# A change to a kernel

A Trainium2 kernel in Tile. Each change is traced through the code before it is run; then its result is given, and at the end why.

## The inputs

From the reference program:

~~~python
kernel_name = 'mk_conv_seq_d2_conv_nchw96_679cf8'
~~~

The reference program's inputs, by name, type and shape:

~~~text
x: float32 [32, 96, 56, 56]
L0_conv_conv_w: float32 [96, 1, 7, 7]
L0_conv_conv_b: float32 [96]
L0_conv_ln_g: float32 [96]
L0_conv_ln_b: float32 [96]
L0_conv_w1: float32 [96, 384]
L0_conv_b1: float32 [384]
L0_conv_w2: float32 [384, 96]
L0_conv_b2: float32 [96]
L0_conv_layer_scale: float32 [96, 1, 1]
L1_conv_conv_w: float32 [96, 1, 5, 5]
L1_conv_conv_b: float32 [96]
L1_conv_x_proj_w: float32 [14, 96]
L1_conv_dt_w: float32 [96, 6]
L1_conv_dt_b: float32 [96]
L1_conv_A_logs: float32 [96, 4]
L1_conv_Ds: float32 [96]
~~~

## The kernel

This version passes the check below.

~~~python
from contextlib import ExitStack
import concourse.bass as bass
import concourse.tile as tile
from concourse import mybir
from concourse._compat import with_exitstack
from concourse.masks import make_identity
F32 = mybir.dt.float32
AF = mybir.ActivationFunctionType
ALU = mybir.AluOpType
PSUM = bass.MemoryType.PSUM
DRAM = bass.MemoryType.DRAM
B, C, H, W = 32, 96, 56, 56
B2, BI = 2, 16
ROWS = B2 * H
COLS = BI * W
HALF = COLS // 2
L = H * W
F = 4 * C
N, R = 4, 6
K1, K2 = 7, 5
WP = 2 * H - 1
CH = 784
NCH = L // CH
BK = CH // 2
LN_EPS = 1e-5
EPS = 1e-9
DG = C // 3
NG = 3
@with_exitstack
def convnext_then_scan_kernel(
    ctx: ExitStack,
    tc: tile.TileContext,
    x: bass.AP,
    c1w: bass.AP,
    c1b: bass.AP,
    ln_g: bass.AP,
    ln_b: bass.AP,
    w1: bass.AP,
    b1: bass.AP,
    w2: bass.AP,
    b2: bass.AP,
    ls: bass.AP,
    c2w: bass.AP,
    c2b: bass.AP,
    xp: bass.AP,
    xpT: bass.AP,
    dtwT: bass.AP,
    dtb: bass.AP,
    alog: bass.AP,
    ds: bass.AP,
    out: bass.AP,
):
    nc = tc.nc
    const = ctx.enter_context(tc.tile_pool(name="const", bufs=1))
    dram = ctx.enter_context(tc.tile_pool(name="dram", bufs=1, space=DRAM))
    conv1_d = dram.tile([C, ROWS, COLS], F32, name="conv1_d")
    block_d = dram.tile([C, ROWS, COLS], F32, name="block_d")
    conv2_d = dram.tile([C, ROWS, COLS], F32, name="conv2_d")
    rstd_d = dram.tile([ROWS, COLS], F32, name="rstd_d")
    taps1_d = dram.tile([C, WP * K1], F32, name="taps1_d")
    taps2_d = dram.tile([C, WP * K2], F32, name="taps2_d")
    def column(src, n, name):
        t = const.tile([n, 1], F32, name=name)
        nc.sync.dma_start(t, src.rearrange("(p o) -> p o", o=1))
        return t
    def across(src, parts, n, name):
        t = const.tile([parts, n], F32, name=name)
        nc.sync.dma_start(t, src.rearrange("(o n) -> o n", o=1).to_broadcast([parts, n]))
        return t
    ident = const.tile([128, 128], F32, name="ident")
    make_identity(nc, ident)
    eps_t = const.tile([128, 1], F32, name="eps_t")
    nc.gpsimd.memset(eps_t, LN_EPS)
    lift_t = const.tile([128, 2], F32, name="lift_t")
    nc.gpsimd.memset(lift_t[:, 0:1], -EPS)
    nc.gpsimd.memset(lift_t[:, 1:2], EPS)
    c1b_t = across(c1b, ROWS, C, "c1b_t")
    c2b_t = across(c2b, ROWS, C, "c2b_t")
    g_t = column(ln_g, C, "g_t")
    lnb_t = column(ln_b, C, "lnb_t")
    b2_t = column(b2, C, "b2_t")
    ls_t = column(ls, C, "ls_t")
    ls_b = across(ls, 128, C, "ls_b")
    dtb_t = column(dtb, C, "dtb_t")
    ds_t = column(ds, C, "ds_t")
    w1_t = const.tile([C, F], F32, name="w1_t")
    nc.sync.dma_start(w1_t, w1)
    b1_t = const.tile([128, 3], F32, name="b1_t")
    nc.sync.dma_start(b1_t, b1.rearrange("(f p) -> p f", p=128))
    w2_t = const.tile([128, 3, C], F32, name="w2_t")
    nc.sync.dma_start(w2_t, w2.rearrange("(f p) c -> p f c", p=128))
    xp_t = const.tile([R, C], F32, name="xp_t")
    nc.sync.dma_start(xp_t, xp[:R, :])
    xpT_t = const.tile([C, R + 2 * N], F32, name="xpT_t")
    nc.sync.dma_start(xpT_t, xpT)
    dtwT_t = const.tile([R, C], F32, name="dtwT_t")
    nc.sync.dma_start(dtwT_t, dtwT)
    a_t = const.tile([128, NG], F32, name="a_t")
    for n in range(N):
        nc.sync.dma_start(
            a_t[n * DG : (n + 1) * DG, :],
            alog[n * C : (n + 1) * C].rearrange("(g p) -> p g", p=DG),
        )
    w1c_t = const.tile([C, F], F32, name="w1c_t")
    b1p_t = const.tile([128, 3], F32, name="b1p_t")
    b2p_t = const.tile([C, 1], F32, name="b2p_t")
    wd_t = const.tile([C, C], F32, name="wd_t")
    bcw_t = const.tile([C, 32], F32, name="bcw_t")
    pick_t = const.tile([128, 128], F32, name="pick_t")
    sel_t = const.tile([128, DG], F32, name="sel_t")
    dsm_t = const.tile([C, C], F32, name="dsm_t")
    with tc.tile_pool(name="prep", bufs=1) as prep, tc.tile_pool(
        name="prep_ps", bufs=1, space=PSUM
    ) as prep_ps:
        for taps_d, cw, k, flip in ((taps1_d, c1w, K1, False), (taps2_d, c2w, K2, True)):
            kt = prep.tile([C, k * k], F32, name=f"kt{k}")
            nc.sync.dma_start(kt, cw)
            pad = prep.tile([C, WP * k], F32, name=f"pad{k}")
            nc.vector.memset(pad, 0.0)
            at = (H - 1 - k // 2) * k
            if flip:
                for i in range(k):
                    j = k - 1 - i
                    nc.vector.tensor_copy(
                        pad[:, at + i * k : at + (i + 1) * k], kt[:, j * k : (j + 1) * k]
                    )
            else:
                nc.vector.tensor_copy(pad[:, at : at + k * k], kt)
            nc.sync.dma_start(taps_d, pad)
        cen = prep.tile([C, C], F32, name="cen")
        nc.vector.tensor_scalar(cen, ident[:C, :C], -1.0 / C, None, ALU.add)
        w1g = prep.tile([C, F], F32, name="w1g")
        nc.vector.tensor_scalar(w1g, w1_t, g_t, None, ALU.mult)
        ps = prep_ps.tile([C, 512], F32, name="ps_w1")
        nc.tensor.matmul(ps[:, :F], lhsT=cen, rhs=w1g, start=True, stop=True)
        nc.vector.tensor_copy(w1c_t, ps[:, :F])
        ps = prep_ps.tile([128, 512], F32, name="ps_b1")
        for f in range(3):
            nc.tensor.matmul(
                ps[:, f : f + 1], lhsT=w1_t[:, f * 128 : (f + 1) * 128], rhs=lnb_t,
                start=True, stop=True,
            )
        nc.vector.tensor_add(b1p_t, ps[:, :3], b1_t)
        for f in range(3):
            nc.vector.tensor_mul(w2_t[:, f, :], w2_t[:, f, :], ls_b)
        nc.vector.tensor_mul(b2p_t, b2_t, ls_t)
        ps = prep_ps.tile([C, 512], F32, name="ps_wd")
        nc.tensor.matmul(ps[:, :C], lhsT=xp_t, rhs=dtwT_t, start=True, stop=True)
        nc.vector.tensor_copy(wd_t, ps[:, :C])
        nc.vector.memset(bcw_t, 0.0)
        nc.vector.tensor_copy(bcw_t[:, : 2 * N], xpT_t[:, R:])
        nc.vector.memset(pick_t, 0.0)
        for k in range(4):
            rows = slice(32 * k, 32 * k + 2 * N)
            for n in range(N):
                at = 32 * k + (k // 2) * N + n
                nc.vector.tensor_copy(
                    pick_t[rows, n * DG : (n + 1) * DG],
                    ident[rows, at : at + 1].to_broadcast([2 * N, DG]),
                )
        for n in range(N):
            rows = slice(n * DG, (n + 1) * DG)
            nc.vector.tensor_copy(sel_t[rows], ident[rows, rows])
        nc.vector.tensor_scalar(dsm_t, ident[:C, :C], ds_t, None, ALU.mult)
        nc.scalar.activation(a_t, a_t, AF.Exp)
        nc.vector.tensor_scalar(a_t, a_t, -1.0, None, ALU.mult)
    def convolve(src, taps_d, k, pool, psum, wts, c, load):
        wt = wts[c % len(wts)]
        for j in range(B2):
            rows = slice(j * H, (j + 1) * H)
            taps = bass.AP(taps_d.tensor, taps_d.offset + c * WP * k, [[k, H], [1, H * k]])
            load.dma_start(
                wt[rows, j * H * k : (j + 1) * H * k],
                taps,
            )
        xt = pool.tile([ROWS, COLS], F32, name=f"xt{k}_{c}", tag="xt")
        nc.sync.dma_start(xt, src[c])
        xv = xt.rearrange("p (b w) -> p b w", w=W)
        wv = wt.rearrange("p (m k) -> p m k", k=k)
        ps = psum.tile([ROWS, 2, 512], F32, name=f"ps{k}_{c}", tag="ps")
        mid = k // 2
        order = [mid] + [i for i in range(k) if i != mid]
        for i, kw in enumerate(order):
            dx = kw - mid
            lo, hi = max(0, -dx), W - max(0, dx)
            for s in range(2):
                pv = ps[:, s, :HALF].rearrange("p (b w) -> p b w", w=W)
                nc.tensor.matmul(
                    pv[:, :, lo:hi],
                    lhsT=wv[:, :, kw],
                    rhs=xv[:, s * (BI // 2) : (s + 1) * (BI // 2), lo + dx : hi + dx],
                    start=(i == 0),
                    stop=(i == k - 1),
                )
        return ps
    def two(t):
        return t.rearrange("p (s q) -> p s q", s=2)
    with tc.tile_pool(name="c1", bufs=3) as pool, tc.tile_pool(
        name="c1k", bufs=1
    ) as keep, tc.tile_pool(name="c1_ps", bufs=4, space=PSUM) as psum:
        wts = [keep.tile([ROWS, ROWS * K1], F32, name=f"wt1_{i}") for i in range(3)]
        for t in wts:
            nc.vector.memset(t, 0.0)
        first = keep.tile([ROWS, COLS], F32, name="first")
        acc1 = keep.tile([ROWS, COLS], F32, name="acc1")
        acc2 = keep.tile([ROWS, COLS], F32, name="acc2")
        nc.vector.memset(acc1, 0.0)
        nc.vector.memset(acc2, 0.0)
        for c in range(C):
            ps = convolve(x, taps1_d, K1, pool, psum, wts, c, nc.sync)
            ht = first if c == 0 else pool.tile([ROWS, COLS], F32, name=f"ht_{c}", tag="ht")
            nc.scalar.activation(
                two(ht), ps[:, :, :HALF], AF.Identity, bias=c1b_t[:, c : c + 1], scale=1.0
            )
            nc.gpsimd.dma_start(conv1_d[c], ht)
            if c:
                dt = pool.tile([ROWS, COLS], F32, name=f"dt_{c}", tag="dt")
                nc.vector.tensor_sub(dt, ht, first)
                nc.vector.tensor_add(acc1, acc1, dt)
                nc.scalar.activation(dt, dt, AF.Square)
                nc.vector.tensor_add(acc2, acc2, dt)
        sq = keep.tile([ROWS, COLS], F32, name="sq")
        nc.vector.tensor_mul(sq, acc1, acc1)
        nc.vector.scalar_tensor_tensor(
            acc2, in0=sq, scalar=-1.0 / C, in1=acc2, op0=ALU.mult, op1=ALU.add
        )
        nc.vector.tensor_scalar(acc2, acc2, 1.0 / C, 0.0, ALU.mult, ALU.max)
        nc.scalar.activation(acc2, acc2, AF.Sqrt, bias=eps_t[:ROWS], scale=1.0)
        nc.vector.reciprocal(acc1, acc2)
        nc.sync.dma_start(rstd_d, acc1)
    with tc.tile_pool(name="mlp", bufs=3) as pool, tc.tile_pool(
        name="mlp_h", bufs=3, space=PSUM
    ) as ps_h, tc.tile_pool(name="mlp_o", bufs=1, space=PSUM) as ps_o:
        for row in range(ROWS):
            j, m = divmod(row, H)
            xrow = j * H + H - 1 - m
            ht = pool.tile([C, COLS], F32, name=f"h_{row}", tag="h")
            nc.sync.dma_start(ht, conv1_d[:, row, :])
            rt = pool.tile([C, COLS], F32, name=f"r_{row}", tag="r")
            nc.sync.dma_start(rt, rstd_d[row : row + 1, :].to_broadcast([C, COLS]))
            xt = pool.tile([C, COLS], F32, name=f"x_{row}", tag="x")
            nc.sync.dma_start(xt, x[:, xrow, :])
            nc.vector.tensor_mul(ht, ht, rt)
            gs = []
            for f in range(3):
                ph = ps_h.tile([128, 2, 512], F32, name=f"ph_{row}_{f}", tag="ph")
                for s in range(2):
                    nc.tensor.matmul(
                        ph[:, s, :HALF],
                        lhsT=w1c_t[:, f * 128 : (f + 1) * 128],
                        rhs=ht[:, s * HALF : (s + 1) * HALF],
                        start=True,
                        stop=True,
                    )
                gt = pool.tile([128, COLS], F32, name=f"g_{row}_{f}", tag="g", bufs=6)
                nc.scalar.activation(
                    two(gt), ph[:, :, :HALF], AF.Gelu, bias=b1p_t[:, f : f + 1], scale=1.0
                )
                gs.append(gt)
            po = ps_o.tile([C, 2, 512], F32, name=f"po_{row}", tag="po")
            for f in range(3):
                for s in range(2):
                    nc.tensor.matmul(
                        po[:, s, :HALF],
                        lhsT=w2_t[:, f, :],
                        rhs=gs[f][:, s * HALF : (s + 1) * HALF],
                        start=(f == 0),
                        stop=(f == 2),
                    )
            ot = pool.tile([C, COLS], F32, name=f"o_{row}", tag="o")
            nc.vector.scalar_tensor_tensor(
                two(ot), in0=po[:, :, :HALF], scalar=b2p_t, in1=two(xt), op0=ALU.add, op1=ALU.add
            )
            nc.gpsimd.dma_start(block_d[:, row, :], ot)
    with tc.tile_pool(name="c2", bufs=3) as pool, tc.tile_pool(
        name="c2k", bufs=1
    ) as keep, tc.tile_pool(name="c2_ps", bufs=4, space=PSUM) as psum:
        wts = [keep.tile([ROWS, ROWS * K2], F32, name=f"wt2_{i}") for i in range(3)]
        for t in wts:
            nc.vector.memset(t, 0.0)
        for c in range(C):
            ps = convolve(block_d, taps2_d, K2, pool, psum, wts, c, nc.sync)
            st = pool.tile([ROWS, COLS], F32, name=f"st_{c}", tag="st")
            nc.scalar.activation(
                two(st), ps[:, :, :HALF], AF.Silu, bias=c2b_t[:, c : c + 1], scale=1.0
            )
            nc.gpsimd.dma_start(conv2_d[c], st)
    with tc.tile_pool(name="sc", bufs=2) as pool, tc.tile_pool(
        name="sc_k", bufs=1, space=PSUM
    ) as ps_k, tc.tile_pool(name="sc_ps", bufs=2, space=PSUM) as ps_bc, tc.tile_pool(
        name="sc_y", bufs=1, space=PSUM
    ) as ps_y:
        pv = ps_k.tile([128, 1024], F32, name="pv")
        nc.vector.memset(pv, 0.0)
        zero = pv[:, 1023:1024].to_broadcast([128, CH])
        run = pv[:, :CH]
        xts: dict = {}
        dus: dict = {}
        bcs: dict = {}
        bns: dict = {}
        reps: dict = {}
        ready: dict = {}
        pys: dict = {}
        carry: dict = {}
        def load(b):
            if b >= B:
                return
            j, i = divmod(b, BI)
            xt = pool.tile([C, L], F32, name=f"xs_{b}", tag="xs", bufs=3)
            nc.sync.dma_start(
                xt.rearrange("p (h w) -> p h w", w=W),
                conv2_d[:, j * H : (j + 1) * H, i * W : (i + 1) * W],
            )
            xts[b] = xt
        def product(ps, wt, xt, start=True, stop=True):
            for s in range(2):
                nc.tensor.matmul(
                    ps[:, s, :BK], lhsT=wt, rhs=xt[:, s * BK : (s + 1) * BK],
                    start=start, stop=stop,
                )
        def deltas(b):
            if b >= B:
                return
            xt = xts[b]
            for q in range(NCH):
                xq = xt[:, q * CH : (q + 1) * CH]
                pz = ps_bc.tile([128, 2, 512], F32, name=f"pz_{b}_{q}", tag="bc")
                product(pz[:C], wd_t, xq)
                du = pool.tile([C, 2, CH], F32, name=f"du_{b}_{q}", tag="du", bufs=6)
                o, z = two(du[:, 0, :]), pz[:C, :, :BK]
                nc.scalar.activation(o, z, AF.Softplus, bias=dtb_t, scale=1.0)
                nc.gpsimd.tensor_mul(du[:, 1, :], du[:, 0, :], xq)
                dus[b, q] = du
            for q in range(NCH):
                pn = ps_bc.tile([128, 2, 512], F32, name=f"pn_{b}_{q}", tag="bc")
                for k in range(4):
                    at = q * CH + (k % 2) * BK
                    nc.tensor.matmul(
                        pn[32 * k : 32 * k + 32, 0, :BK], lhsT=bcw_t, rhs=xt[:, at : at + BK],
                        start=True, stop=True, tile_position=(0, 32 * k),
                    )
                bn = pool.tile([128, BK], F32, name=f"bn_{b}_{q}", tag="bn", bufs=6)
                nc.scalar.copy(bn, pn[:, 0, :BK])
                bns[b, q] = bn
        def spread(b, q):
            du, bn = dus.pop((b, q)), bns.pop((b, q))
            pk = [
                ps_bc.tile([128, 2, 512], F32, name=f"pk_{b}_{q}_{k}", tag="bc") for k in range(2)
            ]
            for k in range(4):
                rows = slice(32 * k, 32 * k + 2 * N)
                nc.tensor.matmul(
                    pk[k // 2][:, k % 2, :BK], lhsT=pick_t[rows], rhs=bn[rows],
                    start=True, stop=True, tile_position=(32 * k, 0),
                )
            bc = pool.tile([128, 2, CH], F32, name=f"bc_{b}_{q}", tag="bc")
            for k in range(2):
                nc.scalar.copy(two(bc[:, k, :]), pk[k][:, :, :BK])
            bcs[b, q] = bc
            for g in range(NG):
                rep = pool.tile([128, 2, CH], F32, name=f"rep_{b}_{q}_{g}", tag=f"rep{g}")
                for n in range(N):
                    nc.sync.dma_start(
                        rep[n * DG : (n + 1) * DG], du[g * DG : (g + 1) * DG]
                    )
                reps[b, q, g] = rep
        def decays(b, q, g):
            if q == NCH:
                b, q = b + 1, 0
            if b >= B:
                return
            if g == 0:
                spread(b, q)
            rep = reps.pop((b, q, g))
            da = pool.tile([128, CH], F32, name=f"da_{b}_{q}_{g}", tag="da", bufs=5)
            nc.scalar.activation(da, rep[:, 0, :], AF.Exp, scale=a_t[:, g : g + 1])
            nc.scalar.activation(da, da, AF.Relu, bias=lift_t[:, 0:1], scale=1.0)
            nc.scalar.activation(da, da, AF.Identity, bias=lift_t[:, 1:2], scale=1.0)
            ut = pool.tile([128, CH], F32, name=f"u_{b}_{q}_{g}", tag="u", bufs=4)
            nc.gpsimd.tensor_mul(ut, rep[:, 1, :], bcs[b, q][:, 0, :])
            ready[b, q, g] = da, ut
        def scan(b, q, g):
            if g == 0:
                py = ps_y.tile([C, 2, 512], F32, name=f"py_{b}_{q}", tag="py")
                product(py, dsm_t, xts[b][:, q * CH : (q + 1) * CH], stop=False)
                pys[b, q] = py
            py = pys[b, q]
            da, ut = ready.pop((b, q, g))
            nc.vector.tensor_tensor_scan(
                run, da, zero, carry["p", g] if q else 1.0 / EPS, ALU.mult, ALU.add
            )
            if q < NCH - 1:
                cp = pool.tile([128, 1], F32, name=f"cp_{b}_{q}_{g}", tag=f"cp{g}")
                nc.vector.tensor_copy(cp, run[:, CH - 1 : CH])
                carry["p", g] = cp
            nc.vector.scalar_tensor_tensor(
                run, in0=run, scalar=1.0, in1=ut, op0=ALU.min, op1=ALU.mult
            )
            ht = pool.tile([128, CH], F32, name=f"hs_{b}_{q}_{g}", tag="hs", bufs=5)
            nc.vector.tensor_tensor_scan(
                ht, da, run, carry["h", g] if q else 0.0, ALU.mult, ALU.add
            )
            carry["h", g] = ht[:, CH - 1 : CH]
            hc = pool.tile([128, CH], F32, name=f"hc_{b}_{q}_{g}", tag="hc", bufs=3)
            nc.gpsimd.tensor_mul(hc, ht, bcs[b, q][:, 1, :])
            for s in range(2):
                nc.tensor.matmul(
                    py[g * DG : (g + 1) * DG, s, :BK], lhsT=sel_t,
                    rhs=hc[:, s * BK : (s + 1) * BK], start=False, stop=True,
                    tile_position=(0, g * DG),
                )
            if g == NG - 1:
                yt = pool.tile([C, CH], F32, name=f"y_{b}_{q}", tag="y")
                nc.scalar.copy(two(yt), py[:, :, :BK])
                nc.sync.dma_start(out[b, :, q * CH : (q + 1) * CH], yt)
        load(0)
        load(1)
        deltas(0)
        for g in range(NG):
            decays(0, 0, g)
        for b in range(B):
            load(b + 2)
            for q in range(NCH):
                if q == 2:
                    deltas(b + 1)
                for g in range(NG):
                    decays(b, q + 1, g)
                    scan(b, q, g)
def kernel(**inputs):
    import numpy as np
    import concourse.bacc as bacc
    from concourse.bass_utils import run_bass_kernel_spmd
    v = {k: np.asarray(a) for k, a in inputs.items()}
    laid = {
        "x": v["x"].reshape(B2, BI, C, H, W).transpose(2, 0, 3, 1, 4).reshape(C, ROWS, COLS),
        "c1w": v["L0_conv_conv_w"].reshape(C, K1 * K1),
        "c1b": v["L0_conv_conv_b"],
        "ln_g": v["L0_conv_ln_g"],
        "ln_b": v["L0_conv_ln_b"],
        "w1": v["L0_conv_w1"],
        "b1": v["L0_conv_b1"],
        "w2": v["L0_conv_w2"],
        "b2": v["L0_conv_b2"],
        "ls": v["L0_conv_layer_scale"].reshape(C),
        "c2w": v["L1_conv_conv_w"].reshape(C, K2 * K2),
        "c2b": v["L1_conv_conv_b"],
        "xp": v["L1_conv_x_proj_w"],
        "xpT": v["L1_conv_x_proj_w"].T,
        "dtwT": v["L1_conv_dt_w"].T,
        "dtb": v["L1_conv_dt_b"],
        "alog": v["L1_conv_A_logs"].T.reshape(N * C),
        "ds": v["L1_conv_Ds"],
    }
    nc = bacc.Bacc("TRN2", target_bir_lowering=False, num_devices=1)
    arrays, args = {}, []
    for name, a in laid.items():
        a = np.ascontiguousarray(a)
        arrays[f"in_{name}_dram"] = a
        args.append(
            nc.dram_tensor(
                f"in_{name}_dram", a.shape, mybir.dt.from_np(a.dtype), kind="ExternalInput"
            ).ap()
        )
    args.append(nc.dram_tensor("out_0_dram", (B, C, L), F32, kind="ExternalOutput").ap())
    with tile.TileContext(nc) as tc:
        convnext_then_scan_kernel(tc, *args)
    r = run_bass_kernel_spmd(nc, [arrays], core_ids=[0])
    return r.results[0]["out_0_dram"].reshape(B, C, H, W)
~~~

## The check

Each version is built for the chip and then run in the instruction-level simulator with its race detector on. The run must end, and the outputs must be finite and agree with the reference within bounds. A version can fail by a data race, a semaphore race, a deadlock, NaN or inf, wrong values, a read of memory that it has not written, or a refusal by the build. The simulator fills memory that was never written with NaN and refuses most reads of bytes that still belong to an earlier tile. Tile gives a tile its slot at its first write; tiles of one tag take their slots in the order in which the code first writes them, while other ready work may be reordered; a deadlock over slots is found when the kernel is built.

## Change 1, to the kernel above

~~~diff
--- before.py
+++ after.py
@@ -290,142 +290,172 @@
     ) as ps_k, tc.tile_pool(name="sc_ps", bufs=2, space=PSUM) as ps_bc, tc.tile_pool(
         name="sc_y", bufs=1, space=PSUM
     ) as ps_y:
+        pin = tc.keep_in_program_order
         pv = ps_k.tile([128, 1024], F32, name="pv")
         nc.vector.memset(pv, 0.0)
         zero = pv[:, 1023:1024].to_broadcast([128, CH])
         run = pv[:, :CH]
+        steps = B * NCH
+        units = steps * NG
         xts: dict = {}
         dus: dict = {}
-        bcs: dict = {}
         bns: dict = {}
+        bts: dict = {}
+        cts: dict = {}
         reps: dict = {}
         ready: dict = {}
+        done: dict = {}
         pys: dict = {}
         carry: dict = {}
         def load(b):
-            if b >= B:
-                return
             j, i = divmod(b, BI)
             xt = pool.tile([C, L], F32, name=f"xs_{b}", tag="xs", bufs=3)
-            nc.sync.dma_start(
+            pin(nc.sync.dma_start(
                 xt.rearrange("p (h w) -> p h w", w=W),
                 conv2_d[:, j * H : (j + 1) * H, i * W : (i + 1) * W],
-            )
+            ))
             xts[b] = xt
+        def tokens(k):
+            b, q = divmod(k, NCH)
+            return xts[b][:, q * CH : (q + 1) * CH]
         def product(ps, wt, xt, start=True, stop=True):
             for s in range(2):
-                nc.tensor.matmul(
+                pin(nc.tensor.matmul(
                     ps[:, s, :BK], lhsT=wt, rhs=xt[:, s * BK : (s + 1) * BK],
                     start=start, stop=stop,
-                )
-        def deltas(b):
-            if b >= B:
-                return
-            xt = xts[b]
-            for q in range(NCH):
-                xq = xt[:, q * CH : (q + 1) * CH]
-                pz = ps_bc.tile([128, 2, 512], F32, name=f"pz_{b}_{q}", tag="bc")
-                product(pz[:C], wd_t, xq)
-                du = pool.tile([C, 2, CH], F32, name=f"du_{b}_{q}", tag="du", bufs=6)
-                o, z = two(du[:, 0, :]), pz[:C, :, :BK]
-                nc.scalar.activation(o, z, AF.Softplus, bias=dtb_t, scale=1.0)
-                nc.gpsimd.tensor_mul(du[:, 1, :], du[:, 0, :], xq)
-                dus[b, q] = du
-            for q in range(NCH):
-                pn = ps_bc.tile([128, 2, 512], F32, name=f"pn_{b}_{q}", tag="bc")
-                for k in range(4):
-                    at = q * CH + (k % 2) * BK
-                    nc.tensor.matmul(
-                        pn[32 * k : 32 * k + 32, 0, :BK], lhsT=bcw_t, rhs=xt[:, at : at + BK],
-                        start=True, stop=True, tile_position=(0, 32 * k),
-                    )
-                bn = pool.tile([128, BK], F32, name=f"bn_{b}_{q}", tag="bn", bufs=6)
-                nc.scalar.copy(bn, pn[:, 0, :BK])
-                bns[b, q] = bn
-        def spread(b, q):
-            du, bn = dus.pop((b, q)), bns.pop((b, q))
-            pk = [
-                ps_bc.tile([128, 2, 512], F32, name=f"pk_{b}_{q}_{k}", tag="bc") for k in range(2)
-            ]
-            for k in range(4):
-                rows = slice(32 * k, 32 * k + 2 * N)
-                nc.tensor.matmul(
-                    pk[k // 2][:, k % 2, :BK], lhsT=pick_t[rows], rhs=bn[rows],
-                    start=True, stop=True, tile_position=(32 * k, 0),
-                )
-            bc = pool.tile([128, 2, CH], F32, name=f"bc_{b}_{q}", tag="bc")
-            for k in range(2):
-                nc.scalar.copy(two(bc[:, k, :]), pk[k][:, :, :BK])
-            bcs[b, q] = bc
-            for g in range(NG):
-                rep = pool.tile([128, 2, CH], F32, name=f"rep_{b}_{q}_{g}", tag=f"rep{g}")
-                for n in range(N):
-                    nc.sync.dma_start(
-                        rep[n * DG : (n + 1) * DG], du[g * DG : (g + 1) * DG]
-                    )
-                reps[b, q, g] = rep
-        def decays(b, q, g):
-            if q == NCH:
-                b, q = b + 1, 0
-            if b >= B:
-                return
+                ))
+        def delta(k):
+            pz = ps_bc.tile([128, 2, 512], F32, name=f"pz_{k}", tag="bc")
+            product(pz[:C], wd_t, tokens(k))
+            du = pool.tile([C, 2, CH], F32, name=f"du_{k}", tag="du", bufs=5)
+            o, z = two(du[:, 0, :]), pz[:C, :, :BK]
+            pin(nc.scalar.activation(o, z, AF.Softplus, bias=dtb_t, scale=1.0))
+            dus[k] = du
+        def rows_bc(k):
+            pn = ps_bc.tile([128, 2, 512], F32, name=f"pn_{k}", tag="bc")
+            for i in range(4):
+                at = (i % 2) * BK
+                pin(nc.tensor.matmul(
+                    pn[32 * i : 32 * i + 32, 0, :BK], lhsT=bcw_t, rhs=tokens(k)[:, at : at + BK],
+                    start=True, stop=True, tile_position=(0, 32 * i),
+                ))
+            bn = pool.tile([128, BK], F32, name=f"bn_{k}", tag="bn", bufs=5)
+            pin(nc.scalar.copy(bn, pn[:, 0, :BK]))
+            bns[k] = bn
+        def delta_x(k):
+            pin(nc.gpsimd.tensor_mul(dus[k][:, 1, :], dus[k][:, 0, :], tokens(k)))
+        def spread_bc(k):
+            bn = bns.pop(k)
+            pk = [ps_bc.tile([128, 2, 512], F32, name=f"pk_{k}_{i}", tag="bc") for i in range(2)]
+            for i in range(4):
+                rows = slice(32 * i, 32 * i + 2 * N)
+                pin(nc.tensor.matmul(
+                    pk[i // 2][:, i % 2, :BK], lhsT=pick_t[rows], rhs=bn[rows],
+                    start=True, stop=True, tile_position=(32 * i, 0),
+                ))
+            bt = pool.tile([128, CH], F32, name=f"bt_{k}", tag="bt", bufs=2)
+            ct = pool.tile([128, CH], F32, name=f"ct_{k}", tag="ct", bufs=3)
+            pin(nc.scalar.copy(two(bt), pk[0][:, :, :BK]))
+            pin(nc.scalar.copy(two(ct), pk[1][:, :, :BK]))
+            bts[k], cts[k] = bt, ct
+        def spread_du(i):
+            k, g = divmod(i, NG)
+            rep = pool.tile([128, 2, CH], F32, name=f"rep_{i}", tag="rep", bufs=4)
+            for n in range(N):
+                pin(nc.sync.dma_start(
+                    rep[n * DG : (n + 1) * DG], dus[k][g * DG : (g + 1) * DG]
+                ))
+            reps[i] = rep
+        def decay(i):
+            k, g = divmod(i, NG)
+            da = pool.tile([128, CH], F32, name=f"da_{i}", tag="da", bufs=5)
+            pin(nc.scalar.activation(da, reps[i][:, 0, :], AF.Exp, scale=a_t[:, g : g + 1]))
+            pin(nc.scalar.activation(da, da, AF.Relu, bias=lift_t[:, 0:1], scale=1.0))
+            pin(nc.scalar.activation(da, da, AF.Identity, bias=lift_t[:, 1:2], scale=1.0))
+            ready[i] = da
+        def drive(i):
+            ut = pool.tile([128, CH], F32, name=f"u_{i}", tag="u", bufs=5)
+            pin(nc.gpsimd.tensor_mul(ut, reps.pop(i)[:, 1, :], bts[i // NG]))
+            ready[i] = ready[i], ut
+        def scan(i):
+            k, g = divmod(i, NG)
+            q = k % NCH
+            da, ut = ready.pop(i)
+            pin(nc.vector.tensor_tensor_scan(
+                run, da, zero, carry["p", g] if q else 1.0 / EPS, ALU.mult, ALU.add
+            ))
+            if q < NCH - 1:
+                cp = pool.tile([128, 1], F32, name=f"cp_{i}", tag=f"cp{g}")
+                pin(nc.vector.tensor_copy(cp, run[:, CH - 1 : CH]))
+                carry["p", g] = cp
+            pin(nc.vector.scalar_tensor_tensor(
+                run, in0=run, scalar=1.0, in1=ut, op0=ALU.min, op1=ALU.mult
+            ))
+            ht = pool.tile([128, CH], F32, name=f"hs_{i}", tag="hs", bufs=5)
+            pin(nc.vector.tensor_tensor_scan(
+                ht, da, run, carry["h", g] if q else 0.0, ALU.mult, ALU.add
+            ))
+            carry["h", g] = ht[:, CH - 1 : CH]
+            done[i] = ht
+        def weigh(i):
+            hc = pool.tile([128, CH], F32, name=f"hc_{i}", tag="hc", bufs=3)
+            pin(nc.gpsimd.tensor_mul(hc, done.pop(i), cts[i // NG]))
+            done[i] = hc
+        def gather(i):
+            k, g = divmod(i, NG)
             if g == 0:
-                spread(b, q)
-            rep = reps.pop((b, q, g))
-            da = pool.tile([128, CH], F32, name=f"da_{b}_{q}_{g}", tag="da", bufs=5)
-            nc.scalar.activation(da, rep[:, 0, :], AF.Exp, scale=a_t[:, g : g + 1])
-            nc.scalar.activation(da, da, AF.Relu, bias=lift_t[:, 0:1], scale=1.0)
-            nc.scalar.activation(da, da, AF.Identity, bias=lift_t[:, 1:2], scale=1.0)
-            ut = pool.tile([128, CH], F32, name=f"u_{b}_{q}_{g}", tag="u", bufs=4)
-            nc.gpsimd.tensor_mul(ut, rep[:, 1, :], bcs[b, q][:, 0, :])
-            ready[b, q, g] = da, ut
-        def scan(b, q, g):
-            if g == 0:
-                py = ps_y.tile([C, 2, 512], F32, name=f"py_{b}_{q}", tag="py")
-                product(py, dsm_t, xts[b][:, q * CH : (q + 1) * CH], stop=False)
-                pys[b, q] = py
-            py = pys[b, q]
-            da, ut = ready.pop((b, q, g))
-            nc.vector.tensor_tensor_scan(
-                run, da, zero, carry["p", g] if q else 1.0 / EPS, ALU.mult, ALU.add
-            )
-            if q < NCH - 1:
-                cp = pool.tile([128, 1], F32, name=f"cp_{b}_{q}_{g}", tag=f"cp{g}")
-                nc.vector.tensor_copy(cp, run[:, CH - 1 : CH])
-                carry["p", g] = cp
-            nc.vector.scalar_tensor_tensor(
-                run, in0=run, scalar=1.0, in1=ut, op0=ALU.min, op1=ALU.mult
-            )
-            ht = pool.tile([128, CH], F32, name=f"hs_{b}_{q}_{g}", tag="hs", bufs=5)
-            nc.vector.tensor_tensor_scan(
-                ht, da, run, carry["h", g] if q else 0.0, ALU.mult, ALU.add
-            )
-            carry["h", g] = ht[:, CH - 1 : CH]
-            hc = pool.tile([128, CH], F32, name=f"hc_{b}_{q}_{g}", tag="hc", bufs=3)
-            nc.gpsimd.tensor_mul(hc, ht, bcs[b, q][:, 1, :])
+                pys[k] = ps_y.tile([C, 2, 512], F32, name=f"py_{k}", tag="py")
+                product(pys[k], dsm_t, tokens(k), stop=False)
+            hc = done.pop(i)
             for s in range(2):
-                nc.tensor.matmul(
-                    py[g * DG : (g + 1) * DG, s, :BK], lhsT=sel_t,
+                pin(nc.tensor.matmul(
+                    pys[k][g * DG : (g + 1) * DG, s, :BK], lhsT=sel_t,
                     rhs=hc[:, s * BK : (s + 1) * BK], start=False, stop=True,
                     tile_position=(0, g * DG),
-                )
-            if g == NG - 1:
-                yt = pool.tile([C, CH], F32, name=f"y_{b}_{q}", tag="y")
-                nc.scalar.copy(two(yt), py[:, :, :BK])
-                nc.sync.dma_start(out[b, :, q * CH : (q + 1) * CH], yt)
-        load(0)
-        load(1)
-        deltas(0)
-        for g in range(NG):
-            decays(0, 0, g)
-        for b in range(B):
-            load(b + 2)
-            for q in range(NCH):
-                if q == 2:
-                    deltas(b + 1)
-                for g in range(NG):
-                    decays(b, q + 1, g)
-                    scan(b, q, g)
+                ))
+        def store(k):
+            b, q = divmod(k, NCH)
+            yt = pool.tile([C, CH], F32, name=f"y_{k}", tag="y")
+            pin(nc.scalar.copy(two(yt), pys.pop(k)[:, :, :BK]))
+            pin(nc.sync.dma_start(out[b, :, q * CH : (q + 1) * CH], yt))
+        PER = NCH * NG
+        for i in range(-9, units + 3):
+            b, at = divmod(i + 9, PER)
+            if b < B:
+                if at == 0:
+                    if b == 0:
+                        load(0)
+                        load(1)
+                    for q in range(2):
+                        delta(b * NCH + q)
+                if at == 1:
+                    for q in range(2, NCH):
+                        delta(b * NCH + q)
+                    for q in range(2):
+                        rows_bc(b * NCH + q)
+                if at == 2:
+                    for q in range(2, NCH):
+                        rows_bc(b * NCH + q)
+                    if b + 2 < B:
+                        load(b + 2)
+            if 0 <= i - 1 < units:
+                weigh(i - 1)
+            if b < B and 1 <= at <= NCH:
+                delta_x(b * NCH + at - 1)
+            if 0 <= i + 6 < units:
+                spread_du(i + 6)
+            if 0 <= i + 3 < units:
+                decay(i + 3)
+            if (i + 4) % NG == 0 and 0 <= (i + 4) // NG < steps:
+                spread_bc((i + 4) // NG)
+            if 0 <= i + 3 < units:
+                drive(i + 3)
+            if i >= 2 and (i - 2) % NG == NG - 1:
+                store((i - 2) // NG)
+            if 0 <= i < units:
+                scan(i)
+            if 0 <= i - 1 < units:
+                gather(i - 1)
 def kernel(**inputs):
     import numpy as np
     import concourse.bacc as bacc
~~~

### Trace

1. The hunks, in order.
- `pin = tc.keep_in_program_order` wraps every instruction of the scan phase after the memset of `pv`.
- `load(b)` loses its guard. Tag `xs` keeps `bufs=3`.
- `deltas` splits into `delta` (tag `du`, 6 to 5 slots), `rows_bc` (tag `bn`, 6 to 5) and `delta_x` on GpSimd.
- `spread` splits into `spread_bc` (new tags `bt`, 2 slots, and `ct`, 3 slots) and `spread_du` (one tag `rep`, 4 slots, replacing three tags of 2).
- `decays` splits into `decay` (`da`, 5) and `drive` (`u`, 4 to 5).
- `scan` splits into `scan`, `weigh` (`hc`, 3), `gather` (`py`, 1 slot, `space=PSUM`) and `store` (`y`, 2 slots).
- A flat loop `for i in range(-9, units + 3)` with fixed offsets replaces the nested loops.

2. Loop bounds. `steps` = 128, `units` = 384, `PER` = 12, so i runs from -9 to 386. Batch b has at = 0 at i = 12b-9. Unit j gets `spread_du` at i = j-6, `decay` and `drive` at j-3, `scan` at j, `weigh` and `gather` at j+1. `spread_bc(k)` comes at i = 3k-4 and `store(k)` at i = 3k+4. The last weigh and gather (unit 383) fall at i = 384 and `store(127)` at i = 385. All units are covered.

3. Is each value made before it is read? Batch 0: `delta(0)`, `delta(1)` at -9; `delta(2)`, `delta(3)`, `rows_bc(0)`, `rows_bc(1)`, `delta_x(0)` at -8; `spread_du(0)` at -6, with both halves of `dus[0]` written. `spread_bc(0)` at -4 follows `rows_bc(0)`. `drive(0)` at -3 has `bts[0]` and `reps[0]`. `delta_x(3)` at -5 precedes `spread_du(9)` at 3. Each dictionary entry exists, and `done[i]` is `ht` until `weigh` replaces it with `hc` one trip later, before `gather`. No missing write here.

4. Slot counts of the working tags, since pinning leaves no freedom to move a writer later.
- `rep`: at trip i, `spread_du(i+6)` comes before `drive(i+3)`, so units i+3 to i+6 are live: 4 of 4.
- `du`: `du_k` is last read by `spread_du(3k+2)` at 3k-4. At 12b-8 the live ones are 4b-1 to 4b+3: 5 of 5.
- `bn`: at 12b-7, `rows_bc(4b+3)` comes before `spread_bc(4b-1)`: 4b-1 to 4b+3, 5 of 5.
- `bt`: `spread_bc(k+1)` at 3k-1 comes before `drive(3k+2)`: 2 of 2.
- `ct`: `ct_k` is last read at 3k+3 and `ct_{k+2}` is written at 3k+2: 3 of 3.
- `da` and `u`: units i to i+3, 4 of 5. `hs`: the carry is read three units later, 4 of 5.
- `py`: `store(k-1)` at i = 3k+1 stands before `gather(3k)` in that trip, so one slot is enough.

5. PSUM: `bc` has 2 slots of two banks, `py` two banks, `pv` two banks, 8 in all, as before. `spread_bc` needs both `bc` slots and its two copies free them before the next user. GpSimd touches only SBUF tiles (`du`, `xs`, `rep`, `bt`, `u`, `ct`, `hs`, `hc`). The Trainium skill (PSUM) says that GpSimd cannot touch PSUM, and no new operand of it lies there.

6. Tag `xs`, 3 slots. `load(0)` and `load(1)` come at i = -9; `load(b + 2)` comes at at == 2, i = 12b-7. For b = 0 that is `load(2)` at i = -7, into the third slot. For b = 1 it is `load(3)` at i = 5, which needs the slot of `xs_0`. Which reads of `xs_0` come after i = 5? `delta`, `rows_bc` and `delta_x` of batch 0 end by i = -5. But `gather` has `product(pys[k], dsm_t, tokens(k), stop=False)` for g == 0, and `tokens(k)` reads `xts[0]` for k = 0 to 3. k = 2 is unit 6, at i = 7; k = 3 is unit 9, at i = 10. So at i = 5 the tiles xs_0, xs_1 and xs_2 are all live and a fourth is written. The load must wait for the matmuls at i = 10.

7. Can the matmuls at i = 10 run while `load(3)` waits? The load is `pin(nc.sync.dma_start(...))`, and in trip 5 it stands before `spread_du(11)`. The replica DMAs are on the same `nc.sync` queue, also pinned: `spread_du(11)` in trip 5, `spread_du(12)` in trip 6, and so on. All of them stand behind the waiting load. Units up to 10 already have their replicas.

8. Who needs `rep_11`? In trip 8, `decay(11)` on ScalarE and `drive(11)` on GpSimd: `tensor_mul(ut, reps.pop(i)[:, 1, :], bts[i // NG])`. Both wait. GpSimd's next pinned instruction is `weigh(8)`, in trip 9; it stands behind `drive(11)`. `gather(8)` in trip 9 reads that `hc`, so TensorE waits there. The next on TensorE is `gather(9)` in trip 10, whose first part is the `product` that reads `xs_0`.
The circle: load(3) -> product of k = 3 -> (TensorE order) gather(8) -> weigh(8) -> (GpSimd order) drive(11) -> rep_11 -> (SP order) load(3).

9. A second circle, independent of GpSimd: `gather(9)` first writes `py_3` and needs the only `py` slot, freed by the ScalarE copy in `store(2)`, trip 10. In ScalarE order that copy stands behind `decay(11)` in trip 8, which waits for `rep_11`. It closes over the same load.

10. Does the earlier version avoid this by code rather than luck? There `load(b + 2)` stood at the start of batch b, after every `scan` of batch b-1 in the program, and `product(py, dsm_t, xts[b]...)` sat inside `scan`. All reads of `xs_{b-1}` therefore preceded the load. The new schedule moves the load five trips ahead of the last read and keeps 3 slots.

11. What does the finding depend on? The body of `keep_in_program_order` is not printed. Its name and its use on every instruction say that pinned instructions of an engine keep the written order. Were it weaker, the scheduler could issue the replica DMAs before the load and the circle would open. A slot is given at the first write and only after the earlier tile's accessors are done, so the load cannot take it early.

12. Forecast. Arithmetic, indices and the other tags hold, several with no slot to spare. The one count that fails is `xs`: four live tiles in three slots from i = 5. With pinned queues that closes a circle on every schedule, and the build should find it before any value is computed. A deadlock is expected.

Verdict before the run: it deadlocks (chance of passing: 5 in 100).

### Result

The version deadlocked.

~~~text
DeadlockException: Deadlock detected!
Tile xs_3_8455 (needed by I-8456, InstDMACopy from kernel.py::313) is waiting for a slot of tag 'xs' of pool 'sc' (bufs=3); all of that tag's slots are held by xs_0_8160, xs_1_8162, xs_2_8213.
If the tiles on a line above must be live at the same time, raise bufs= for their tag or give some of them another tag.
  line 495, in kernel: with tile.TileContext(nc) as tc:
~~~

## Trying a fix

Step 6 found this fault: xs_3 is load(3), pinned at i = 5 while xs_0, xs_1 and xs_2 fill bufs=3. The last read of xs_0 is the product of gather(9) at i = 10. The load must follow that read; moving it costs no SBUF, unlike a fourth slot.

~~~diff
--- before.py
+++ after.py
@@ -437,6 +437,6 @@
                     for q in range(2, NCH):
                         rows_bc(b * NCH + q)
-                    if b + 2 < B:
-                        load(b + 2)
+                if at == 8 and b + 2 < B:
+                    load(b + 2)
             if 0 <= i - 1 < units:
                 weigh(i - 1)
~~~

load(b + 2) now comes at i = 12b-1, one trip after gather(12b-3) reads xs_{b-1} for the last time, so its wait points only backwards. Its first reader, delta of batch b+2, comes at 12b+15. No space total changes. Recounting du, bn, rep, bt, ct, hs, hc and py finds every release before the next write. A race or ordering fault hidden by the failed build remains the main risk. Chance of passing: 88 in 100.

The patched version passed the check.

The build found no deadlock and the run passed, which confirms that the order of `load(b + 2)` was the fault; the patched version was not run on a chip. The patch cures it and keeps the whole stagger. It gives up lead: the load now stands 16 trips before its first `delta`, not 22. "The load must follow that read" is stricter than needed: following it is enough, but even with three slots the load may stand before the read, as long as nothing queued behind it is needed for that read. By the code, `load(3)` at its old place in the trip but in trip 10 would close no circle, since the last replica that `gather(9)` waits for, that of `decay(13)`, is queued in trip 7; this was not tried. `bufs=4` on `xs` is another place to mend, at 12,544 bytes per partition, and was not tried either.

## Why change 1 failed

The rule comes from the check's text and the message: with every slot of a tag held, the first write of a further tile waits until the last use of one of the holders, here the oldest. That wait is harmless where this use stands earlier in the written order, since no pinned queue can then hold it behind the load. That the pins keep written order is inferred from the name `keep_in_program_order`. In the kernel before the change, `load(b + 2)` followed every `scan` of batch b-1, and the `product` that reads `xs` stood inside `scan`.

On a chip. The build stops while the instructions are being ordered, so no program exists and nothing reaches a chip.

The trace in hindsight. The forecast was right. Step 6 decided it, and steps 7 and 8 close the circle. The result confirms the tag, the three holders and the waiting load. Step 11 rested on the unprinted body of `keep_in_program_order`; the deadlock fits its reading, but the message does not state it. The second circle, in step 9, runs over the same load, and the patched version has neither: its load follows the read. The pass also agrees with the exact slot counts of step 4.

To carry over. When a rewrite staggers a loop and pins the instructions, find for each tag the trip of the last read of the oldest tile and the trip of the write that needs its slot. If the write stands earlier, follow what is queued behind it to see whether that last read depends on it.
